# Rework of the attention chain: per-head K·V and output-projection products with a slot layout, and a new key-sum reduction and store path

A Trainium2 kernel in raw Bass, reviewed for correctness before it was run.

## The reference

~~~python
import numpy as np
import jax
import jax.numpy as jnp
def _softmax(x, axis=-1):
    return jax.nn.softmax(x, axis=axis)
def _gelu(x):
    return jax.nn.gelu(x, approximate=True)
def _silu(x):
    return jax.nn.silu(x)
def _sigmoid(x):
    return jax.nn.sigmoid(x)
def _layernorm(x, axis=-1, eps=1e-05):
    m = jnp.mean(x, axis=axis, keepdims=True)
    v = jnp.var(x, axis=axis, keepdims=True)
    return (x - m) / jnp.sqrt(v + eps)
def _scatter_add(tgt, idx, src, axis=0):
    return tgt.at[idx].add(src)
def _segment_sum(src, seg, n):
    return jax.ops.segment_sum(src, seg, n)
kernel_name = 'mk_seq_preln_d1_jaxref_r4_2c2511'
def setup_inputs(seed: int=0):
    np.random.seed(seed)
    _w = jnp.asarray
    def _L0_attn_setup():
        import jax, jax.numpy as jnp
        import numpy as np
        B, N, D = (4, 1024, 256)
        H, DH = (16, 64)
        EPS = 1e-06
        key = jax.random.key(seed)
        ks = jax.random.split(key, 6)
        s = 1.0 / np.sqrt(D)
        return {'x': jax.random.normal(ks[0], (B, N, D), dtype=jnp.float32), 'Wq': jax.random.normal(ks[1], (D, H * DH), dtype=jnp.float32) * s, 'Wk': jax.random.normal(ks[2], (D, H * DH), dtype=jnp.float32) * s, 'Wv': jax.random.normal(ks[3], (D, H * DH), dtype=jnp.float32) * s, 'Wo': jax.random.normal(ks[4], (H * DH, D), dtype=jnp.float32) * s, 'bo': jnp.zeros((D,), dtype=jnp.float32)}
    _L0_attn_in = _L0_attn_setup()
    def _L0_ffn_setup():
        import jax, jax.numpy as jnp
        import numpy as np
        import math
        BETA = 0.9
        THRESHOLD = 1.0
        NUM_STEPS = 5
        ALPHA = 2.0
        @jax.custom_vjp
        def spike_fn(u):
            return (u > 0).astype(u.dtype)
        def _spike_fwd(u):
            return (spike_fn(u), u)
        def _spike_bwd(u, g):
            s = jnp.pi / 2.0 * ALPHA * u
            return (g * (ALPHA / 2.0) / (1.0 + s * s),)
        spike_fn.defvjp(_spike_fwd, _spike_bwd)
        key = jax.random.key(seed)
        k1, k2, k3 = jax.random.split(key, 3)
        n_embd = 256
        x = jax.random.normal(k1, (4, 512, n_embd), dtype=jnp.float32)
        W_fc = jax.random.normal(k2, (4 * n_embd, n_embd), dtype=jnp.float32) / math.sqrt(n_embd)
        W_proj = jax.random.normal(k3, (n_embd, 4 * n_embd), dtype=jnp.float32) / math.sqrt(4 * n_embd)
        return {'x': x, 'W_fc': W_fc, 'W_proj': W_proj}
    _L0_ffn_in = _L0_ffn_setup()
    _d = {'L0_attn_x': _L0_attn_in['x'], 'L0_attn_Wq': _L0_attn_in['Wq'], 'L0_attn_Wk': _L0_attn_in['Wk'], 'L0_attn_Wv': _L0_attn_in['Wv'], 'L0_attn_Wo': _L0_attn_in['Wo'], 'L0_attn_bo': _L0_attn_in['bo'], 'L0_ffn_W_fc': _L0_ffn_in['W_fc'], 'L0_ffn_W_proj': _L0_ffn_in['W_proj']}
    _x0 = _d['L0_attn_x']
    _d['L0_attn_x'] = jax.random.normal(jax.random.fold_in(jax.random.key(seed), 1), (4, 2048, 256), dtype=_x0.dtype)
    del _x0
    return _d
def reference(L0_attn_x, L0_attn_Wq, L0_attn_Wk, L0_attn_Wv, L0_attn_Wo, L0_attn_bo, L0_ffn_W_fc, L0_ffn_W_proj):
    def _L0_attn_ref(x, Wq, Wk, Wv, Wo, bo):
        import jax, jax.numpy as jnp
        import numpy as np
        B, N, D = (4, 1024, 256)
        H, DH = (16, 64)
        EPS = 1e-06
        def split_heads(t):
            b, n, _ = t.shape
            return t.reshape(b, n, H, DH).transpose(0, 2, 1, 3)
        q = split_heads(x @ Wq)
        k = split_heads(x @ Wk)
        v = split_heads(x @ Wv)
        q = jax.nn.elu(q) + 1.0
        k = jax.nn.elu(k) + 1.0
        k_sum = k.sum(axis=2)
        z = jnp.einsum('bhnd,bhd->bhn', q, k_sum)[..., None] + EPS
        kv = jnp.einsum('bhnd,bhne->bhde', k, v)
        out = jnp.einsum('bhnd,bhde->bhne', q, kv) / z
        out = out.transpose(0, 2, 1, 3).reshape(x.shape[0], x.shape[1], H * DH)
        return out @ Wo + bo
    def _L0_ffn_ref(x, W_fc, W_proj):
        import jax, jax.numpy as jnp
        import numpy as np
        import math
        BETA = 0.9
        THRESHOLD = 1.0
        NUM_STEPS = 5
        ALPHA = 2.0
        @jax.custom_vjp
        def spike_fn(u):
            return (u > 0).astype(u.dtype)
        def _spike_fwd(u):
            return (spike_fn(u), u)
        def _spike_bwd(u, g):
            s = jnp.pi / 2.0 * ALPHA * u
            return (g * (ALPHA / 2.0) / (1.0 + s * s),)
        spike_fn.defvjp(_spike_fwd, _spike_bwd)
        h = jnp.square(jax.nn.relu(jnp.einsum('bsd,fd->bsf', x, W_fc)))
        y = jnp.einsum('bsf,df->bsd', h, W_proj)
        def step(mem, _):
            reset = jax.lax.stop_gradient(spike_fn(mem - THRESHOLD))
            mem_new = BETA * mem + y - reset * THRESHOLD
            spk = spike_fn(mem_new - THRESHOLD)
            return (mem_new, spk)
        mem0 = jnp.zeros_like(y)
        _, spks = jax.lax.scan(step, mem0, None, length=NUM_STEPS)
        return jnp.sum(spks, axis=0) / NUM_STEPS
    x = L0_attn_x
    x = x + _L0_attn_ref(_layernorm(x, axis=-1), L0_attn_Wq, L0_attn_Wk, L0_attn_Wv, L0_attn_Wo, L0_attn_bo)
    x = x + _L0_ffn_ref(_layernorm(x, axis=-1), L0_ffn_W_fc, L0_ffn_W_proj)
    return x
_drawn_inputs = setup_inputs
def setup_inputs(seed=0):
    import zlib
    import numpy as np
    out = dict(_drawn_inputs(seed))
    spreads = {'L0_attn_bo': (0.0, 0.1)}
    factors = {'L0_attn_Wq': 3.478}
    for name, (base, spread) in spreads.items():
        noise = np.random.default_rng([zlib.crc32(name.encode()), seed]).standard_normal(out[name].shape)
        drawn = base * np.exp(spread * noise) if base else spread * noise
        out[name] = jnp.asarray(drawn.astype(out[name].dtype))
    for name, factor in factors.items():
        out[name] = (out[name] * factor).astype(out[name].dtype)
    return out
~~~

## The kernel before

This version passed the check below.

Parts that the change does not touch are left out, as marked.

~~~python
from contextlib import ExitStack
import concourse.bass as bass
import numpy as np
from concourse import mybir
ACT = mybir.ActivationFunctionType
ALU = mybir.AluOpType
AX = mybir.AxisListType
F32 = mybir.dt.float32
F16 = mybir.dt.float16
P = 128
HI, LO = 0, 1
PRODUCTS = ((HI, HI), (HI, LO), (LO, HI))
LN_EPS = 1e-5
EXP_LN_SET = 6
Z_EPS = 1e-6
QK_SCALE = 16.0
FC_SCALE = 16.0
PROJ_SCALE = 256.0
QN_SCALE = 256.0
M_SCALE = 64.0
def spike_thresholds(beta=0.9, threshold=1.0, steps=5):
    f = np.float32
# ... lines 23 to 39 left out
    return found
def wait_past(eng, sem, count):
    if count > 0:
        eng.wait_ge(sem, count)
def build(nc, x_in, Wq_in, Wk_in, Wv_in, Wo_in, bo_in, Wfc_in, Wproj_in, out):
    B, N, D = x_in.shape
    HD = Wq_in.shape[1]
    F = Wfc_in.shape[0]
    DH = 64
    H = HD // DH
    C2 = D // P
    PAIRS = HD // P
    FB = F // P
    TILES = B * N // P
    BT = TILES // B
    CHUNKS = TILES // 4
    HALF = 512
    assert (D, HD, F, N) == (256, 1024, 1024, 2048)
    THRESHOLDS = spike_thresholds()
    x_rows = x_in.rearrange("b n d -> (b n) d")
    out_rows = out.rearrange("b n d -> (b n) d")
    xT_spill = nc.dram_tensor("xT_spill", [TILES * P, 2 * D], F16).ap()
    ks_rows = nc.dram_tensor("ks_rows", [B, HD], F32).ap()
    ctx = ExitStack()
    with ctx:
        def sb(name, shape, dt):
            return ctx.enter_context(nc.sbuf_tensor(name, shape, dt))
        def sem(name):
            return ctx.enter_context(nc.semaphore(name))
# ... lines 69 to 79 left out
        h = sb("h", [P, 2, 2, FB, HALF], F16)
        gT = h[:, :, :, :, :].rearrange("p a b c d -> p (a b c d)").bitcast(F32).rearrange(
            "p (b c n) -> p b c n", b=B, c=C2)
        x2 = sb("x2", [P, 16 * D], F32)
        wo = x2[:, 8 * D:8 * D + PAIRS * D].rearrange("p (j n) -> p j n", j=PAIRS)
        wv = sb("wv", [P, C2, HD], F32)
        xn2T = sb("xn2T", [P, 2, 2 * C2, HALF], F16)
        wk = xn2T[:, :, :, :].rearrange("p a b c -> p (a b c)").rearrange("p (h c n) -> p h c n", h=2, c=C2)
        h_f = sb("h_f", [P, 4, HALF], F32)
        kvT = h_f[:, :, :].rearrange("p a b -> p (a b)").rearrange("p (r j n) -> p r j n", r=2, j=PAIRS)
        h_r = sb("h_r", [P, 2, HALF], F32)
        feat = sb("feat", [P, 2, HD], F32)
        feat16 = sb("feat16", [P, 2, 2, HD], F16)
        xnat = sb("xnat", [P, 4, 2, D], F16)
        xT = sb("xT", [P, 4, 2 * C2, P], F16)
        x_t = sb("x_t", [P, 4, D], F32)
        xn = sb("xn", [P, 2, D], F32)
# ... lines 97 to 104 left out
        logv = sb("logv", [P, 4], F32)
        seed = sb("seed", [P, 4], F32)
        newt = sb("newt", [P, 4, 3], F32)
        zsum = sb("zsum", [P, 2, H], F32)
        zeps = sb("zeps", [P, 2, H], F32)
        rz = sb("rz", [P, 2, H], F32)
        krow = sb("krow", [P, B, 32], F32)
        rk = sb("rk", [P, B, PAIRS], F32)
        rks = sb("rks", [P, B, PAIRS], F32)
        proj = ctx.enter_context(nc.psum_tensor("proj", [P, 2, HD], F32))
        acc = ctx.enter_context(nc.psum_tensor("acc", [P, 4, HALF], F32))
        consts_ready = sem("consts_ready")
        kvT_zeroed = sem("kvT_zeroed")
        w_loaded = {n: sem(f"w_loaded_{n}") for n in ("fc", "proj", "q", "v", "o", "bo")}
        wk_loaded = sems("wk_loaded", 4)
        w_hi = sem("w_hi")
        w_split = sem("w_split")
        w_turned = sems("w_turned", 4)
        xa_loaded = sems("xa_loaded", 4)
        xnT_ready = sems("xnT_ready", 4)
        xnT_spilled = sems("xnT_spilled", 4)
        k_proj, k_neg, k_exp, k_elu = sem("k_proj"), sem("k_neg"), sem("k_exp"), sem("k_elu")
        k_hi, k_lo = sem("k_hi"), sem("k_lo")
        k_added = sem("k_added")
        g_done = sem("g_done")
        g_copied = [sem("g_copied_act"), sem("g_copied_dve")]
        ks_full, ks_taken, rk_ready, rks_ready = sem("ks_full"), sem("ks_taken"), sem("rk_ready"), sem("rks_ready")
        ks_stored = sems("ks_stored", B)
        ks_loaded = sems("ks_loaded", B)
        chain_full = sem("chain_full")
        chain_free = sem("chain_free")
        m_hi = sem("m_hi")
        xT_loaded = sems("xT_loaded", 4)
        xb_loaded = sems("xb_loaded", 4)
        q_proj, q_neg, q_exp, q_elu = sem("q_proj"), sem("q_neg"), sem("q_exp"), sem("q_elu")
        q_ks, q_z, q_zeps, q_rz = sem("q_ks"), sem("q_z"), sem("q_zeps"), sem("q_rz")
        q_norm, q_hi, q_lo = sem("q_norm"), sem("q_hi"), sem("q_lo")
# ... lines 142 to 161 left out
        def x2_at(n):
            return x2[:, n % 16 * D:(n % 16 + 1) * D]
        def m_at(b, part, j):
            o = b * (2 * PAIRS * D) + (part * PAIRS + j) * D
            return m_all[:, o:o + D]
        def ks_at(b):
            return ks_all[:, b * HD:(b + 1) * HD]
        def k_feat(n):
            return feat[:, n % 4, :] if n % 4 < 2 else x2[:, (n % 4 - 2) * HD:(n % 4 - 1) * HD]
        def y_at(n):
            return acc[:, 1 - (n % 2 if n >= TILES - 8 else 0), 0:D]
        def in_order(b):
            return [("kv", b, 0)] + [("m", b, i) for i in range(PAIRS // 2)]
        JOBS = [job for b in range(B) for job in in_order(b)]
        CHAIN = {t: [] for t in range(TILES + 16)}
        for b in range(B):
            CHAIN[2 * b + 1] = in_order(b)[:1]
            CHAIN[2 * b + 2] = in_order(b)[1:]
        def chain_part(t):
            jobs = [(JOBS.index(job), *job) for job in CHAIN[t]]
            return jobs[:2], jobs[2:]
        def through(*job):
            return JOBS.index(job) + 1
        def chain_bank(n):
            return acc[:, 1 + n % 3, :]
        def flat(w, part):
            return w[:, part, :, :].rearrange("p c n -> p (c n)")
        SPLIT = {"k": (QK_SCALE, 0, [flat(wk, part) for part in (HI, LO)]),
                 "fc": (FC_SCALE, 1, [wnat[:, 0, part, :] for part in (HI, LO)]),
                 "proj": (PROJ_SCALE, 2, [wnat[:, 1, part, :] for part in (HI, LO)]),
                 "q": (QK_SCALE, 3, [flat(wq, part) for part in (HI, LO)])}
        PIECES = [("k", i) for i in (0, 2, 1, 3)] + [(w, i) for w in ("fc", "proj", "q") for i in range(4)]
        SPLIT_AT = {6: ("fc", 0), 8: ("fc", 1), 10: ("fc", 2), 12: ("fc", 3),
# ... lines 195 to 201 left out
        def _(sp):
            def load_x(n, loaded):
                sp.dma_start(x_t[:, n % 4, :], x_rows[rows(n), :]).then_inc(loaded[n % 4], 16)
            def load_piece(w, i):
                blocks, half = slice(2 * i, 2 * i + 2), slice(i % 2 * HALF, (i % 2 + 1) * HALF)
                if w == "fc":
                    src = Wfc_in.rearrange("(f p) d -> p f d", p=P)[:, blocks, :]
                elif w == "o":
                    src = Wo_in.rearrange("(j p) d -> p j d", p=P)[:, blocks, :]
                else:
                    src = {"k": Wk_in, "q": Wq_in, "v": Wv_in, "proj": Wproj_in}[w][i // 2 * P:(i // 2 + 1) * P, half]
                if w == "v":
                    dst = wv[:, i // 2, half]
                elif w == "o":
                    dst = wo[:, blocks, :]
                else:
                    dst = stage[:, SPLIT[w][1], i * HALF:(i + 1) * HALF]
                    if w == "fc":
                        dst = dst.rearrange("p (f d) -> p f d", f=2)
                sp.dma_start(dst, src).then_inc(wk_loaded[i] if w == "k" else w_loaded[w], 16)
            def turn_xn(n):
                sp.wait_ge(ln1.lo, n + 1)
                wait_past(sp, k_proj, n - 3)
                wait_past(sp, xnT_spilled[n % 4], 16 * (n // 4))
# ... lines 226 to 231 left out
            def load_x_a(n):
                sp.wait_ge(ln1.norm, n - 3)
                load_x(n, xa_loaded)
            def turn_weight(w, part, i, dst):
                if part == HI and i == 0:
                    sp.wait_ge(w_split, 8 + 4 * w)
                sp.dma_start_transpose(dst[:, part, 4 * i:4 * i + 4, :], wnat[:, w, part, i * HALF:(i + 1) * HALF]
                                       ).then_inc(w_turned[2 * w + part], 16)
            def store_ks(b):
                sp.wait_ge(ks_taken, b + 1)
                blocks = ks_rows[b, :].rearrange("(j a r) -> a j r", a=4, r=32)
                for a in range(4):
                    sp.dma_start(blocks[a], krow[32 * a:32 * a + PAIRS, b, :]).then_inc(ks_stored[b], 16)
            def load_ks(b):
                if b == 0:
                    for i in range(4):
                        sp.wait_ge(w_turned[i], 64)
                sp.wait_ge(ks_stored[b], 64)
                sp.dma_start(ks_at(b), ks_rows[b, :].partition_broadcast(P)).then_inc(ks_loaded[b], 16)
            LOADS = {1: ("fc", "fc"), 2: ("fc", "fc")}
# ... lines 252 to 267 left out
            for n in range(TILES):
# ... lines 269 to 283 left out
                if n == 21:
                    sp.dma_start(bo_all[:, :], bo_in.partition_broadcast(P)).then_inc(w_loaded["bo"], 16)
                if n in (45, 46, 53):
                    load_ks({45: 0, 46: 1, 53: 2}[n])
# ... lines 288 to 299 left out
            def turn_xn2(n):
                sp.wait_ge(ln2.lo, n + 1)
                wait_past(sp, f1_done, FB * (n // 4 - 1))
                u = n % 4
# ... lines 304 to 315 left out
            for t in range(TILES + 16):
# ... lines 317 to 324 left out
                if live(t - 2):
                    if t - 2 == 0:
                        sp.wait_ge(ks_full, B)
                    turn_q(t - 2)
                if t == 3:
# ... lines 330 to 335 left out
        def _(pe):
            def project(slot, u, w, split=False):
                for half in range(2):
                    n = 0
                    for c2 in range(C2):
                        if split:
                            pe.wait_ge(w_split, 2 * half + c2 + 1)
                        for left, right in PRODUCTS:
                            n += 1
# ... lines 345 to 356 left out
            def g_tile(n):
                b, first = n // BT, n % BT == 0
                pe.wait_ge(k_lo, n + 1)
                for c2 in range(C2):
                    for half in range(2):
                        if first:
                            wait_past(pe, g_copied[c2], 2 * (b - 1) + half + 1)
                            if c2 * 2 + half == 3:
                                wait_past(pe, ks_taken, b)
                        for i, (left, right) in enumerate(PRODUCTS):
                            mm = pe.matmul(acc[:, c2 * 2 + half, :], xnat[:, n % 4, left, c2 * P:(c2 + 1) * P],
                                           feat16[:, n % 2, right, half * HALF:(half + 1) * HALF],
                                           start=(first and i == 0), stop=True, skip_group_check=True)
                mm.then_inc(g_done, 1)
            def ks_job(b):
                pe.wait_ge(k_added, BT * (b + 1) + 1)
                pe.wait_ge(g_copied[1], 2 * (b + 1))
                for j in range(PAIRS):
                    mm = pe.matmul(acc[:, 3, j:j + 1], kacc[:, b, j * P:(j + 1) * P], ones[:, 0:1],
                                   start=True, stop=True)
                mm.then_inc(ks_full, 1)
            pe.wait_ge(consts_ready, 3)
            pe.wait_ge(xa_loaded[0], 16)
            warm = ones[:, :].bitcast(F16)
            for i in range(36):
                pe.matmul(acc[:, 3, 0:2 * P], warm[:, 0:P], warm, start=True, stop=True)
            k_tile(0)
            for n in range(TILES):
                if live(n + 1):
                    k_tile(n + 1)
                if n > 1 and n % BT == 1:
                    ks_job(n // BT - 1)
                if n:
                    g_tile(n - 1)
            pe.wait_ge(w_split, 16)
            pe.wait_ge(k_elu, TILES - 1)
            q_tile(0)
            g_tile(TILES - 1)
            def chain_job(n, kind, b, i):
                bank = chain_bank(n)
                wait_past(pe, chain_free, n - 2)
                if kind == "kv":
                    for j in range(PAIRS):
                        for c2 in range(C2):
                            for head in range(2):
                                own = slice(head * DH, (head + 1) * DH)
                                cols = slice(j * P + head * DH, j * P + (head + 1) * DH)
                                mm = pe.matmul(bank[own, j * DH:(j + 1) * DH], wv[:, c2, cols], gT[:, b, c2, cols],
                                               start=(c2 == 0), stop=(c2 == C2 - 1))
                else:
                    pe.wait_ge(chain_free, through("kv", b, 0))
                    for j in (2 * i, 2 * i + 1):
                        mm = pe.matmul(bank[:, (j % 2) * D:(j % 2 + 1) * D], kvT[:, b % 2, j, :], wo[:, j, :],
                                       start=True, stop=True)
                mm.then_inc(chain_full, 1)
            def o_tile(n):
                pe.wait_ge(qT_ready[n % 4], 16 * (n // 4 + 1))
                wait_past(pe, x2_done, n)
                i = 0
                for j in range(PAIRS):
                    for left, right in PRODUCTS:
                        i += 1
                        mm = pe.matmul(acc[:, 0, 0:D], qT[:, n % 4, left * PAIRS + j, :], m_at(n // BT, right, j),
                                       start=(i == 1), stop=(i == PAIRS * len(PRODUCTS)))
                mm.then_inc(o_done, 1)
            def f1_block(c, f):
                if f == 0:
# ... lines 424 to 427 left out
                for c2 in range(C2):
                    for left, right in PRODUCTS:
                        i += 1
                        mm = pe.matmul(acc[:, 2 + f % 2, :], wfcT[:, left, f * C2 + c2, :], xn2T[:, c % 2, right * C2 + c2, :],
                                       start=(i == 1), stop=(i == C2 * len(PRODUCTS)))
                mm.then_inc(f1_done, 1)
            def f1_quarter(n):
                f1_block(n // 4, 2 * (n % 4))
                f1_block(n // 4, 2 * (n % 4) + 1)
            def f2_tile(n):
                c, u = n // 4, n % 4
                one_by_one = n == TILES - 4
                if u == 0:
                    pe.wait_ge(h_lo, FB * (c + 1) - (2 if one_by_one else 0))
                ahead = n > TILES - 8
                wait_past(pe, spike_steps, 5 * (n - ahead))
                i = 0
                for f in range(FB):
                    if one_by_one and f >= FB - 2:
                        pe.wait_ge(h_lo, FB * c + f + 1)
                    for left, right in PRODUCTS:
                        i += 1
                        mm = pe.matmul(y_at(n), h[:, c % 2, left, f, u * P:(u + 1) * P], wpT[:, right, f::FB, :],
                                       start=(i == 1), stop=(i == FB * len(PRODUCTS)))
                mm.then_inc(f2_done, 1)
            for t in range(1, TILES + 16):
                early, late = chain_part(t)
                kv_step = bool(early) and early[0][1] == "kv"
                if live(t) and kv_step:
                    if t == 1:
                        pe.wait_ge(k_elu, TILES)
                    q_tile(t)
                for job in early:
                    if job[0] == 0:
                        ks_job(B - 1)
                        pe.wait_ge(g_copied[0], 2 * B)
                        pe.wait_ge(ks_taken, B)
                        pe.wait_ge(w_loaded["v"], 64)
                        pe.wait_ge(w_loaded["o"], 64)
                    chain_job(*job)
                if live(t) and not kv_step:
                    q_tile(t)
                if live(t - 9) and t > 9:
                    f1_quarter(t - 9)
                if live(t - 3):
                    if t == 3:
                        pe.wait_ge(chain_free, through("m", 0, PAIRS // 2 - 1))
                        pe.wait_ge(m_hi, PAIRS)
                    o_tile(t - 3)
                if t == 9:
                    pe.wait_ge(chain_free, len(JOBS))
                    pe.wait_ge(m_hi, B * PAIRS)
                    for i in range(4):
                        pe.wait_ge(w_turned[i], 64)
                    f1_quarter(0)
                for job in late:
                    chain_job(*job)
                if live(t - 13):
                    if t - 13 == TILES - 8:
                        pe.wait_ge(x2_done, TILES)
                    f2_tile(t - 13)
        @block.scalar
        def _(act):
            def seed_rstd(ln, n):
# ... lines 492 to 494 left out
                act.wait_ge(ln.log, n + 1)
                act.activation(seed[:, u:u + 1], logv[:, u:u + 1], ACT.Exp, scale=-0.5).then_inc(ln.seed, 1)
            def xn_hi(ln, n):
                act.wait_ge(ln.norm, n + 1)
                act.activation(xnat[:, n % 4, HI, :], xn[:, n % 2, :], ACT.Copy).then_inc(ln.hi, 1)
            def neg_part(slot, dst, neg):
                act.activation(dst, proj[:, slot, :], ACT.Relu, scale=-1.0 / QK_SCALE).then_inc(neg, 1)
            def exp_part(dst, neg, exp, count):
                act.wait_ge(neg, count)
                act.activation(dst, dst, ACT.Exp, bias=ln16[:, :], scale=-1.0).then_inc(exp, 1)
            def k_neg_tile(n):
                act.wait_ge(k_proj, n + 1)
                wait_past(act, k_lo, n - 3)
                wait_past(act, k_added, n - 2 if n >= 4 else 0)
                neg_part(n % 2, k_feat(n), k_neg)
            def k_exp_tile(n):
                exp_part(k_feat(n), k_neg, k_exp, n + 1)
            def k_hi_tile(n):
                act.wait_ge(k_elu, n + 1)
                wait_past(act, g_done, n - 1)
                act.activation(feat16[:, n % 2, HI, :], k_feat(n), ACT.Copy).then_inc(k_hi, 1)
            def copy_g(b):
                act.wait_ge(g_done, BT * (b + 1))
                for half in range(2):
                    act.activation(gT[:, b, 0, half * HALF:(half + 1) * HALF], acc[:, half, :],
                                   ACT.Copy).then_inc(g_copied[0], 1)
            def split_hi(w, i):
                n, src, hi, _, scale = split_of(w, i)
                if w == "k":
                    act.wait_ge(wk_loaded[i], 16)
                elif i == 0:
                    act.wait_ge(w_loaded[w], 64)
                act.activation(hi, src, ACT.Copy, scale=scale).then_inc(w_hi, 1)
            def xn_hi_a(n):
                wait_past(act, g_done, n - 3)
# ... lines 530 to 552 left out
                if live(n + 3):
                    seed_rstd(ln1, n + 3)
                if live(n + 1):
                    k_neg_tile(n + 1)
                if n in SPLIT_AT:
                    split_hi(*SPLIT_AT[n])
            def chain_read(n, kind, b, i):
                if kind == "m":
                    act.wait_ge(chain_full, n + 1)
                    act.wait_ge(rks_ready, b + 1)
                    for j in (2 * i, 2 * i + 1):
                        act.activation(m_at(b, HI, j), chain_bank(n)[:, (j % 2) * D:(j % 2 + 1) * D],
                                       ACT.Copy, scale=rks[:, b, j:j + 1]).then_inc(m_hi, 1)
            def q_exp_tile(n):
                act.wait_ge(q_proj, n + 1)
                wait_past(act, q_lo, n - 1)
                neg_part(n % 2, feat[:, n % 2, :], q_neg)
                exp_part(feat[:, n % 2, :], q_neg, q_exp, n + 1)
            def q_hi_tile(n):
                act.wait_ge(q_norm, n + 1)
                if live(n - 2):
                    act.wait_ge(qT_ready[(n - 2) % 4], 16 * ((n - 2) // 4 + 1))
                act.activation(feat16[:, n % 2, HI, :], feat[:, n % 2, :], ACT.Copy).then_inc(q_hi, 1)
            def xn_hi_b(n):
                wait_past(act, xn2T_ready[n % 4], 16 * (n // 4))
                xn_hi(ln2, n)
            def relu_block(k):
                act.wait_ge(f1_done, k + 1)
                wait_past(act, h_sq, k - 1)
                act.activation(h_r[:, k % 2, :], acc[:, 2 + k % 2, :], ACT.Relu,
                               scale=1.0 / FC_SCALE ** 2).then_inc(h_relu, 1)
            def square_block(k):
                act.wait_ge(h_relu, k + 1)
                wait_past(act, h_lo, k - 3)
                act.activation(h_f[:, k % 4, :], h_r[:, k % 2, :], ACT.Square, scale=FC_SCALE).then_inc(h_sq, 1)
            def h_hi_block(k):
                c, f = k // FB, k % FB
                act.wait_ge(h_sq, k + 1)
                wait_past(act, f2_done, 4 * (c - 1))
                act.activation(h[:, c % 2, HI, f, :], h_f[:, k % 4, :], ACT.Copy).then_inc(h_hi, 1)
            act.wait_ge(k_lo, TILES - 3)
            act.wait_ge(k_added, TILES - 2)
# ... lines 595 to 599 left out
            for t in range(TILES + 16):
                if live(t - 4):
                    seed_rstd(ln2, t - 4)
                blocks = (2 * (t - 9), 2 * (t - 9) + 1) if live(t - 9) else ()
                for k in blocks:
                    relu_block(k)
                for k in blocks:
                    square_block(k)
                early, late = chain_part(t)
                for job in early:
                    chain_read(*job)
                if live(t) and t:
                    q_exp_tile(t)
                for job in late:
                    chain_read(*job)
                if live(t - 4):
                    xn_hi_b(t - 4)
                for k in blocks:
                    h_hi_block(k)
                if live(t - 1):
                    q_hi_tile(t - 1)
        @block.vector
        def _(dve):
            def ln_stats(ln, src, n):
                dve.bn_stats(bn6[:, n % 4, :], src).then_inc(ln.bn, 1)
                dve.wait_ge(ln.bn, n + 1)
                dve.bn_aggr(mv[:, n % 4, :], bn6[:, n % 4, :]).then_inc(ln.stats, 1)
            def newton(ln, n):
                u = n % 4
                r0, p, q, r1 = seed[:, u:u + 1], newt[:, u, 0:1], newt[:, u, 1:2], newt[:, u, 2:3]
                dve.wait_ge(ln.seed, n + 1)
                dve.tensor_scalar(p, mv[:, u, 1:2], LN_EPS, r0, ALU.add, ALU.mult).then_inc(ln.newton, 1)
                dve.wait_ge(ln.newton, 3 * n + 1)
                dve.tensor_scalar(q, p, r0, -0.5, ALU.mult, ALU.mult).then_inc(ln.newton, 1)
                dve.wait_ge(ln.newton, 3 * n + 2)
                dve.tensor_scalar(r1, q, 1.5, r0, ALU.add, ALU.mult).then_inc(ln.newton, 1)
            def normalise(ln, src, n):
                u = n % 4
                dve.wait_ge(ln.newton, 3 * n + 3)
                dve.tensor_scalar(xn[:, n % 2, :], src, mv[:, u, 0:1], newt[:, u, 2:3],
                                  ALU.subtract, ALU.mult).then_inc(ln.norm, 1)
            def xn_lo(ln, n):
                dve.wait_ge(ln.hi, n + 1)
                dve.tensor_tensor(xnat[:, n % 4, LO, :], xn[:, n % 2, :], xnat[:, n % 4, HI, :],
                                  ALU.subtract).then_inc(ln.lo, 1)
            def elu_plus_one(slot, dst):
                return dve.scalar_tensor_tensor(out=dst, in0=proj[:, slot, :], scalar=QK_SCALE,
                                                in1=dst, op0=ALU.add, op1=ALU.max)
            def split_lo(w, i):
                n, src, hi, lo, scale = split_of(w, i)
                dve.wait_ge(w_hi, n + 1)
                dve.scalar_tensor_tensor(out=lo, in0=src, scalar=scale, in1=hi, op0=ALU.mult,
                                         op1=ALU.subtract).then_inc(w_split, 1)
            def copy_g(b):
                dve.wait_ge(g_done, BT * (b + 1))
                for half in range(2):
                    dve.tensor_copy(gT[:, b, 1, half * HALF:(half + 1) * HALF], acc[:, 2 + half, :]).then_inc(g_copied[1], 1)
            def take_ks(b):
                dve.wait_ge(ks_full, b + 1)
                dve.reciprocal(rk[:, b, :], acc[:, 3, 0:PAIRS]).then_inc(rk_ready, 1)
                dve.transpose(krow[:, b, :], acc[:, 3, 0:32]).then_inc(ks_taken, 1)
                dve.wait_ge(rk_ready, b + 1)
                dve.tensor_scalar(rks[:, b, :], rk[:, b, :], M_SCALE, None, ALU.mult).then_inc(rks_ready, 1)
            def stats_a(n):
                dve.wait_ge(xa_loaded[n % 4], 16 * (n // 4 + 1))
                ln_stats(ln1, x_t[:, n % 4, :], n)
            def normalise_a(n):
                normalise(ln1, x_t[:, n % 4, :], n)
            def k_lo_tile(n):
                dve.wait_ge(k_hi, n + 1)
                dve.tensor_tensor(feat16[:, n % 2, LO, :], k_feat(n), feat16[:, n % 2, HI, :],
                                  ALU.subtract).then_inc(k_lo, 1)
            dve.memset(ln16[:, :], float(np.log(QK_SCALE))).then_inc(consts_ready, 1)
            dve.memset(eps[:, :], LN_EPS).then_inc(consts_ready, 1)
            dve.memset(ones[:, :], 1.0).then_inc(consts_ready, 1)
            dve.wait_ge(consts_ready, 3)
            stats_a(0)
# ... lines 677 to 687 left out
            for n in range(TILES + 1):
# ... lines 689 to 700 left out
                if live(n + 2):
                    xn_lo(ln1, n + 2)
                if 1 < n < TILES and n % BT == 1:
                    take_ks(n // BT - 1)
                if live(n):
                    dve.wait_ge(k_exp, n + 1)
                    elu_plus_one(n % 2, k_feat(n)).then_inc(k_elu, 1)
            def chain_read(n, kind, b, i):
                bank = chain_bank(n)
                dve.wait_ge(chain_full, n + 1)
                if kind == "kv":
                    if b >= 2:
                        dve.wait_ge(chain_full, through("m", b - 2, PAIRS // 2 - 1))
                    src = bank.rearrange("p (j n) -> p j n", j=PAIRS)
                    for head in range(2):
                        own = slice(head * DH, (head + 1) * DH)
                        copied = dve.tensor_copy(kvT[own, b % 2, :, own], src[own, :, :])
                    copied.then_inc(chain_free, 1)
                else:
                    dve.wait_ge(m_hi, PAIRS * b + 2 * i + 2)
                    dve.wait_ge(rks_ready, b + 1)
                    for j in (2 * i, 2 * i + 1):
                        lo = dve.scalar_tensor_tensor(
                            out=m_at(b, LO, j), in0=bank[:, (j % 2) * D:(j % 2 + 1) * D],
                            scalar=rks[:, b, j:j + 1], in1=m_at(b, HI, j), op0=ALU.mult, op1=ALU.subtract)
                    lo.then_inc(chain_free, 1)
            def spike_step(n, k):
                y = y_at(n)
                level = THRESHOLDS[k] * PROJ_SCALE
                if k == 0:
                    dve.wait_ge(f2_done, n + 1)
                    wait_past(dve, out_ready, n)
                    dve.tensor_scalar(spikes[:, :], y, level, None, ALU.is_gt).then_inc(spike_steps, 1)
                else:
                    dve.wait_ge(spike_steps, 5 * n + k)
                    dve.scalar_tensor_tensor(out=spikes[:, :], in0=y, scalar=level, in1=spikes[:, :],
                                             op0=ALU.is_gt, op1=ALU.add).then_inc(spike_steps, 1)
            def write_out(n):
                dve.wait_ge(spike_steps, 5 * n + 5)
                wait_past(dve, out_stored[n % 4], 16 * (n // 4))
                dve.scalar_tensor_tensor(out=out_t[:, n % 4, :], in0=spikes[:, :], scalar=1.0 / len(THRESHOLDS),
                                         in1=x2_at(n), op0=ALU.mult, op1=ALU.add).then_inc(out_ready, 1)
            def q_elu_tile(n):
                dve.wait_ge(q_exp, n + 1)
                elu_plus_one(n % 2, feat[:, n % 2, :]).then_inc(q_elu, 1)
            def q_steps(n):
# ... lines 747 to 752 left out
                if n % BT == 0:
                    dve.wait_ge(ks_loaded[n // BT], 16)
                dve.tensor_tensor(feat[:, slot, :], feat[:, slot, :], ks_at(n // BT), ALU.mult).then_inc(q_ks, 1)
                yield
                dve.wait_ge(q_ks, n + 1)
                dve.tensor_reduce(zsum[:, slot, :], heads, AX.X, ALU.add).then_inc(q_z, 1)
                yield
                dve.wait_ge(q_z, n + 1)
                dve.tensor_scalar(zeps[:, slot, :], zsum[:, slot, :], Z_EPS * QK_SCALE ** 2, 1.0 / QN_SCALE,
                                  ALU.add, ALU.mult).then_inc(q_zeps, 1)
                yield
                dve.wait_ge(q_zeps, n + 1)
                wait_past(dve, q_norm, n - 1)
                dve.reciprocal(rz[:, slot, :], zeps[:, slot, :]).then_inc(q_rz, 1)
                yield
            def residual(n):
                dve.wait_ge(o_done, n + 1)
                dve.wait_ge(x_biased, n + 1)
                dve.scalar_tensor_tensor(out=x2_at(n), in0=acc[:, 0, 0:D], scalar=1.0 / (QN_SCALE * M_SCALE),
                                         in1=x_t[:, n % 4, :], op0=ALU.mult, op1=ALU.add).then_inc(x2_done, 1)
            def stats_b(n):
                dve.wait_ge(x2_done, n + 1)
                ln_stats(ln2, x2_at(n), n)
            q_elu_tile(0)
            copy_g(B - 1)
            dve.wait_ge(kvT_zeroed, 1)
            dve.wait_ge(k_added, TILES + 1)
            for t in range(TILES + 16):
                early, late = chain_part(t)
                if t == 1:
                    take_ks(B - 1)
                    early, late = [], early
                q = q_steps(t - 1) if live(t - 1) else iter(())
                for k in range(5):
                    next(q, None)
                    for job in early[2 * k:2 * k + 2]:
                        chain_read(*job)
                    if live(t - 14):
                        spike_step(t - 14, k)
                if live(t - 14):
                    write_out(t - 14)
                if live(t - 4):
                    newton(ln2, t - 4)
                    normalise(ln2, x2_at(t - 4), t - 4)
                if live(t - 3):
                    residual(t - 3)
                if live(t - 4):
                    xn_lo(ln2, t - 4)
                if live(t - 3):
                    stats_b(t - 3)
                for job in late:
                    chain_read(*job)
        @block.gpsimd
        def _(pool):
            def add_k(n):
                b = n // BT
                pool.wait_ge(k_elu, n + 1)
                pool.wait_ge(ln1.lo, min(n + 4, TILES))
                pool.wait_ge(k_added, n + 1)
                pool.tensor_tensor(kacc[:, b, :], kacc[:, b, :], k_feat(n), ALU.add).then_inc(k_added, 1)
            pool.memset(kacc, 0.0).then_inc(k_added, 1)
            for n in range(TILES):
                add_k(n)
                if n == 1:
                    pool.memset(h_f[:, :, :], 0.0).then_inc(kvT_zeroed, 1)
            def bias_x(n):
                pool.wait_ge(xb_loaded[n % 4], 16 * (n // 4 + 1))
                pool.tensor_tensor(x_t[:, n % 4, :], x_t[:, n % 4, :], bo_all[:, :], ALU.add).then_inc(x_biased, 1)
            def normalise_q(n):
                heads = feat[:, n % 2, :].rearrange("p (h d) -> p h d", h=H)
                pool.wait_ge(q_rz, n + 1)
                pool.tensor_tensor(heads, heads, rz[:, n % 2, :].unsqueeze(2).to_broadcast([P, H, DH]),
                                   ALU.mult).then_inc(q_norm, 1)
            def q_lo_tile(n):
                pool.wait_ge(q_hi, n + 1)
                pool.tensor_tensor(feat16[:, n % 2, LO, :], feat[:, n % 2, :], feat16[:, n % 2, HI, :],
                                   ALU.subtract).then_inc(q_lo, 1)
            def h_lo_block(k):
                c, f = k // FB, k % FB
                pool.wait_ge(h_hi, k + 1)
                pool.tensor_tensor(h[:, c % 2, LO, f, :], h_f[:, k % 4, :], h[:, c % 2, HI, f, :],
                                   ALU.subtract).then_inc(h_lo, 1)
            pool.wait_ge(w_loaded["bo"], 16)
            for t in range(TILES + 16):
                if live(t - 2):
# ... lines 838 to 844 left out
_INS = ['L0_attn_x', 'L0_attn_Wq', 'L0_attn_Wk', 'L0_attn_Wv', 'L0_attn_Wo', 'L0_attn_bo', 'L0_ffn_W_fc', 'L0_ffn_W_proj']
def kernel(**inputs):
# ... lines 847 to 852 left out
    for name in _INS:
        a = _np.ascontiguousarray(inputs[name])
        arrays[f"in_{name}_dram"] = a
        args.append(nc.dram_tensor(f"in_{name}_dram", a.shape, _mybir.dt.from_np(a.dtype), kind="ExternalInput").ap())
    shape = arrays["in_L0_attn_x_dram"].shape
    args.append(nc.dram_tensor("out_0_dram", shape, _mybir.dt.float32, kind="ExternalOutput").ap())
# ... lines 859 to 862 left out
~~~

## The change

The change removes the zero-padded block-diagonal K·V matrix. Each head's 64×64 block is packed into one of eight slots per partition half, `Wo` is loaded in the matching order, and the output projection runs as 64×64 row- and column-tiled matmuls, with one bank per row tile. K·V then needs one copy per batch and the chain drops from five jobs to three. Key sums are produced as replicated rows by using ones as the stationary operand, so each store is four short row DMAs and a DVE block transpose supplies the per-partition reciprocals.

~~~diff
--- before.py
+++ after.py
@@ -85,9 +85,9 @@
         wv = sb("wv", [P, C2, HD], F32)
         xn2T = sb("xn2T", [P, 2, 2 * C2, HALF], F16)
         wk = xn2T[:, :, :, :].rearrange("p a b c -> p (a b c)").rearrange("p (h c n) -> p h c n", h=2, c=C2)
         h_f = sb("h_f", [P, 4, HALF], F32)
-        kvT = h_f[:, :, :].rearrange("p a b -> p (a b)").rearrange("p (r j n) -> p r j n", r=2, j=PAIRS)
+        kvT = h_f[:, 0:2, :]
         h_r = sb("h_r", [P, 2, HALF], F32)
         feat = sb("feat", [P, 2, HD], F32)
         feat16 = sb("feat16", [P, 2, 2, HD], F16)
         xnat = sb("xnat", [P, 4, 2, D], F16)
@@ -107,15 +107,15 @@
         newt = sb("newt", [P, 4, 3], F32)
         zsum = sb("zsum", [P, 2, H], F32)
         zeps = sb("zeps", [P, 2, H], F32)
         rz = sb("rz", [P, 2, H], F32)
-        krow = sb("krow", [P, B, 32], F32)
+        krow = sb("krow", [P, PAIRS * 32], F32)
+        kturn = sb("kturn", [P, PAIRS, 32], F32)
         rk = sb("rk", [P, B, PAIRS], F32)
         rks = sb("rks", [P, B, PAIRS], F32)
         proj = ctx.enter_context(nc.psum_tensor("proj", [P, 2, HD], F32))
         acc = ctx.enter_context(nc.psum_tensor("acc", [P, 4, HALF], F32))
         consts_ready = sem("consts_ready")
-        kvT_zeroed = sem("kvT_zeroed")
         w_loaded = {n: sem(f"w_loaded_{n}") for n in ("fc", "proj", "q", "v", "o", "bo")}
         wk_loaded = sems("wk_loaded", 4)
         w_hi = sem("w_hi")
         w_split = sem("w_split")
@@ -127,9 +127,10 @@
         k_hi, k_lo = sem("k_hi"), sem("k_lo")
         k_added = sem("k_added")
         g_done = sem("g_done")
         g_copied = [sem("g_copied_act"), sem("g_copied_dve")]
-        ks_full, ks_taken, rk_ready, rks_ready = sem("ks_full"), sem("ks_taken"), sem("rk_ready"), sem("rks_ready")
+        ks_full, ks_turned, ks_taken = sem("ks_full"), sem("ks_turned"), sem("ks_taken")
+        rk_ready, rks_ready = sem("rk_ready"), sem("rks_ready")
         ks_stored = sems("ks_stored", B)
         ks_loaded = sems("ks_loaded", B)
         chain_full = sem("chain_full")
         chain_free = sem("chain_free")
@@ -169,22 +170,18 @@
         def k_feat(n):
             return feat[:, n % 4, :] if n % 4 < 2 else x2[:, (n % 4 - 2) * HD:(n % 4 - 1) * HD]
         def y_at(n):
             return acc[:, 1 - (n % 2 if n >= TILES - 8 else 0), 0:D]
+        M_JOBS = 2
         def in_order(b):
-            return [("kv", b, 0)] + [("m", b, i) for i in range(PAIRS // 2)]
+            return [("kv", b, 0)] + [("m", b, i) for i in range(M_JOBS)]
         JOBS = [job for b in range(B) for job in in_order(b)]
-        CHAIN = {t: [] for t in range(TILES + 16)}
-        for b in range(B):
-            CHAIN[2 * b + 1] = in_order(b)[:1]
-            CHAIN[2 * b + 2] = in_order(b)[1:]
-        def chain_part(t):
-            jobs = [(JOBS.index(job), *job) for job in CHAIN[t]]
-            return jobs[:2], jobs[2:]
+        KV_AT = {2 * b + 1: b for b in range(B)}
+        M_AT = {2 * b + 2: b for b in range(B)}
         def through(*job):
             return JOBS.index(job) + 1
-        def chain_bank(n):
-            return acc[:, 1 + n % 3, :]
+        def m_half(g, qq):
+            return acc[:, 2 + g, qq * D:(qq + 1) * D]
         def flat(w, part):
             return w[:, part, :, :].rearrange("p c n -> p (c n)")
         SPLIT = {"k": (QK_SCALE, 0, [flat(wk, part) for part in (HI, LO)]),
                  "fc": (FC_SCALE, 1, [wnat[:, 0, part, :] for part in (HI, LO)]),
@@ -206,15 +203,16 @@
                 blocks, half = slice(2 * i, 2 * i + 2), slice(i % 2 * HALF, (i % 2 + 1) * HALF)
                 if w == "fc":
                     src = Wfc_in.rearrange("(f p) d -> p f d", p=P)[:, blocks, :]
                 elif w == "o":
-                    src = Wo_in.rearrange("(j p) d -> p j d", p=P)[:, blocks, :]
+                    side, four = i // 2, slice(i % 2 * 4, i % 2 * 4 + 4)
+                    src = Wo_in.rearrange("(q g s e) d -> g s e q d", g=2, s=2, e=DH)[side, i % 2]
                 else:
                     src = {"k": Wk_in, "q": Wq_in, "v": Wv_in, "proj": Wproj_in}[w][i // 2 * P:(i // 2 + 1) * P, half]
                 if w == "v":
                     dst = wv[:, i // 2, half]
                 elif w == "o":
-                    dst = wo[:, blocks, :]
+                    dst = wo[side * DH:(side + 1) * DH, four, :]
                 else:
                     dst = stage[:, SPLIT[w][1], i * HALF:(i + 1) * HALF]
                     if w == "fc":
                         dst = dst.rearrange("p (f d) -> p f d", f=2)
@@ -240,9 +238,10 @@
             def store_ks(b):
                 sp.wait_ge(ks_taken, b + 1)
                 blocks = ks_rows[b, :].rearrange("(j a r) -> a j r", a=4, r=32)
                 for a in range(4):
-                    sp.dma_start(blocks[a], krow[32 * a:32 * a + PAIRS, b, :]).then_inc(ks_stored[b], 16)
+                    sp.dma_start(blocks[a:a + 1], krow[32 * a:32 * a + 1, :].rearrange("p (j r) -> p j r", r=32)
+                                 ).then_inc(ks_stored[b], 16)
             def load_ks(b):
                 if b == 0:
                     for i in range(4):
                         sp.wait_ge(w_turned[i], 64)
@@ -370,10 +369,11 @@
                 mm.then_inc(g_done, 1)
             def ks_job(b):
                 pe.wait_ge(k_added, BT * (b + 1) + 1)
                 pe.wait_ge(g_copied[1], 2 * (b + 1))
-                for j in range(PAIRS):
-                    mm = pe.matmul(acc[:, 3, j:j + 1], kacc[:, b, j * P:(j + 1) * P], ones[:, 0:1],
+                groups = kacc[:, b, :].rearrange("p (j a r) -> p a j r", a=4, r=32)
+                for a in range(4):
+                    mm = pe.matmul(acc[32 * a:32 * a + 32, 3, 0:PAIRS * 32], ones[:, 0:32], groups[:, a],
                                    start=True, stop=True)
                 mm.then_inc(ks_full, 1)
             pe.wait_ge(consts_ready, 3)
             pe.wait_ge(xa_loaded[0], 16)
@@ -391,24 +391,29 @@
             pe.wait_ge(w_split, 16)
             pe.wait_ge(k_elu, TILES - 1)
             q_tile(0)
             g_tile(TILES - 1)
-            def chain_job(n, kind, b, i):
-                bank = chain_bank(n)
-                wait_past(pe, chain_free, n - 2)
-                if kind == "kv":
-                    for j in range(PAIRS):
-                        for c2 in range(C2):
-                            for head in range(2):
-                                own = slice(head * DH, (head + 1) * DH)
-                                cols = slice(j * P + head * DH, j * P + (head + 1) * DH)
-                                mm = pe.matmul(bank[own, j * DH:(j + 1) * DH], wv[:, c2, cols], gT[:, b, c2, cols],
-                                               start=(c2 == 0), stop=(c2 == C2 - 1))
-                else:
-                    pe.wait_ge(chain_free, through("kv", b, 0))
-                    for j in (2 * i, 2 * i + 1):
-                        mm = pe.matmul(bank[:, (j % 2) * D:(j % 2 + 1) * D], kvT[:, b % 2, j, :], wo[:, j, :],
-                                       start=True, stop=True)
+            def kv_job(b):
+                wait_past(pe, chain_free, through("kv", b - 1, 0) if b else 0)
+                for slot in range(PAIRS):
+                    for c2 in range(C2):
+                        for side in range(2):
+                            head = 4 * (slot % 4) + 2 * side + slot // 4
+                            cols = slice(head * DH, (head + 1) * DH)
+                            mm = pe.matmul(acc[side * DH:(side + 1) * DH, 1, slot * DH:(slot + 1) * DH],
+                                           wv[:, c2, cols], gT[:, b, c2, cols], start=(c2 == 0), stop=(c2 == C2 - 1))
+                mm.then_inc(chain_full, 1)
+            def m_job(b, i):
+                pe.wait_ge(chain_free, through("kv", b, 0))
+                wait_past(pe, chain_free, JOBS.index(("m", b, i)))
+                for qq in range(2):
+                    for s in range(2):
+                        for side in range(2):
+                            slot = 4 * s + 2 * i + qq
+                            own = slice(side * DH, (side + 1) * DH)
+                            mm = pe.matmul(m_half(side, qq)[s * DH:(s + 1) * DH, :],
+                                           kvT[own, b % 2, slot * DH:(slot + 1) * DH], wo[own, slot, :],
+                                           start=True, stop=True)
                 mm.then_inc(chain_full, 1)
             def o_tile(n):
                 pe.wait_ge(qT_ready[n % 4], 16 * (n // 4 + 1))
                 wait_past(pe, x2_done, n)
@@ -450,39 +455,39 @@
                         mm = pe.matmul(y_at(n), h[:, c % 2, left, f, u * P:(u + 1) * P], wpT[:, right, f::FB, :],
                                        start=(i == 1), stop=(i == FB * len(PRODUCTS)))
                 mm.then_inc(f2_done, 1)
             for t in range(1, TILES + 16):
-                early, late = chain_part(t)
-                kv_step = bool(early) and early[0][1] == "kv"
-                if live(t) and kv_step:
+                if live(t) and t in KV_AT:
                     if t == 1:
                         pe.wait_ge(k_elu, TILES)
                     q_tile(t)
-                for job in early:
-                    if job[0] == 0:
-                        ks_job(B - 1)
-                        pe.wait_ge(g_copied[0], 2 * B)
-                        pe.wait_ge(ks_taken, B)
-                        pe.wait_ge(w_loaded["v"], 64)
-                        pe.wait_ge(w_loaded["o"], 64)
-                    chain_job(*job)
-                if live(t) and not kv_step:
+                if t == 1:
+                    ks_job(B - 1)
+                    pe.wait_ge(g_copied[0], 2 * B)
+                    pe.wait_ge(ks_taken, B)
+                    pe.wait_ge(w_loaded["v"], 64)
+                    pe.wait_ge(w_loaded["o"], 64)
+                if t in KV_AT:
+                    kv_job(KV_AT[t])
+                if t in M_AT:
+                    m_job(M_AT[t], 0)
+                if live(t) and t not in KV_AT:
                     q_tile(t)
                 if live(t - 9) and t > 9:
                     f1_quarter(t - 9)
                 if live(t - 3):
                     if t == 3:
-                        pe.wait_ge(chain_free, through("m", 0, PAIRS // 2 - 1))
+                        pe.wait_ge(chain_free, through("m", 0, M_JOBS - 1))
                         pe.wait_ge(m_hi, PAIRS)
                     o_tile(t - 3)
                 if t == 9:
                     pe.wait_ge(chain_free, len(JOBS))
                     pe.wait_ge(m_hi, B * PAIRS)
                     for i in range(4):
                         pe.wait_ge(w_turned[i], 64)
                     f1_quarter(0)
-                for job in late:
-                    chain_job(*job)
+                if t in M_AT:
+                    m_job(M_AT[t], 1)
                 if live(t - 13):
                     if t - 13 == TILES - 8:
                         pe.wait_ge(x2_done, TILES)
                     f2_tile(t - 13)
@@ -555,15 +560,16 @@
                 if live(n + 1):
                     k_neg_tile(n + 1)
                 if n in SPLIT_AT:
                     split_hi(*SPLIT_AT[n])
-            def chain_read(n, kind, b, i):
-                if kind == "m":
-                    act.wait_ge(chain_full, n + 1)
-                    act.wait_ge(rks_ready, b + 1)
-                    for j in (2 * i, 2 * i + 1):
-                        act.activation(m_at(b, HI, j), chain_bank(n)[:, (j % 2) * D:(j % 2 + 1) * D],
-                                       ACT.Copy, scale=rks[:, b, j:j + 1]).then_inc(m_hi, 1)
+            def m_hi_job(b, i):
+                act.wait_ge(chain_full, through("m", b, i))
+                act.wait_ge(rks_ready, b + 1)
+                for side in range(2):
+                    for qq in range(2):
+                        j = 2 * (2 * i + qq) + side
+                        act.activation(m_at(b, HI, j), m_half(side, qq), ACT.Copy,
+                                       scale=rks[:, b, j:j + 1]).then_inc(m_hi, 1)
             def q_exp_tile(n):
                 act.wait_ge(q_proj, n + 1)
                 wait_past(act, q_lo, n - 1)
                 neg_part(n % 2, feat[:, n % 2, :], q_neg)
@@ -604,15 +610,14 @@
                 for k in blocks:
                     relu_block(k)
                 for k in blocks:
                     square_block(k)
-                early, late = chain_part(t)
-                for job in early:
-                    chain_read(*job)
+                if t in M_AT:
+                    m_hi_job(M_AT[t], 0)
                 if live(t) and t:
                     q_exp_tile(t)
-                for job in late:
-                    chain_read(*job)
+                if t in M_AT:
+                    m_hi_job(M_AT[t], 1)
                 if live(t - 4):
                     xn_hi_b(t - 4)
                 for k in blocks:
                     h_hi_block(k)
@@ -655,10 +660,15 @@
                 for half in range(2):
                     dve.tensor_copy(gT[:, b, 1, half * HALF:(half + 1) * HALF], acc[:, 2 + half, :]).then_inc(g_copied[1], 1)
             def take_ks(b):
                 dve.wait_ge(ks_full, b + 1)
-                dve.reciprocal(rk[:, b, :], acc[:, 3, 0:PAIRS]).then_inc(rk_ready, 1)
-                dve.transpose(krow[:, b, :], acc[:, 3, 0:32]).then_inc(ks_taken, 1)
+                dve.transpose(kturn[:, :, :], acc[:, 3, 0:PAIRS * 32].rearrange("p (j r) -> p j r", r=32)
+                              ).then_inc(ks_turned, 1)
+                if b:
+                    dve.wait_ge(ks_stored[b - 1], 64)
+                dve.tensor_copy(krow[:, :], acc[:, 3, 0:PAIRS * 32]).then_inc(ks_taken, 1)
+                dve.wait_ge(ks_turned, b + 1)
+                dve.reciprocal(rk[:, b, :], kturn[:, :, 0]).then_inc(rk_ready, 1)
                 dve.wait_ge(rk_ready, b + 1)
                 dve.tensor_scalar(rks[:, b, :], rk[:, b, :], M_SCALE, None, ALU.mult).then_inc(rks_ready, 1)
             def stats_a(n):
                 dve.wait_ge(xa_loaded[n % 4], 16 * (n // 4 + 1))
@@ -704,27 +714,24 @@
                     take_ks(n // BT - 1)
                 if live(n):
                     dve.wait_ge(k_exp, n + 1)
                     elu_plus_one(n % 2, k_feat(n)).then_inc(k_elu, 1)
-            def chain_read(n, kind, b, i):
-                bank = chain_bank(n)
-                dve.wait_ge(chain_full, n + 1)
-                if kind == "kv":
-                    if b >= 2:
-                        dve.wait_ge(chain_full, through("m", b - 2, PAIRS // 2 - 1))
-                    src = bank.rearrange("p (j n) -> p j n", j=PAIRS)
-                    for head in range(2):
-                        own = slice(head * DH, (head + 1) * DH)
-                        copied = dve.tensor_copy(kvT[own, b % 2, :, own], src[own, :, :])
-                    copied.then_inc(chain_free, 1)
-                else:
-                    dve.wait_ge(m_hi, PAIRS * b + 2 * i + 2)
-                    dve.wait_ge(rks_ready, b + 1)
-                    for j in (2 * i, 2 * i + 1):
+            def take_kv(b):
+                dve.wait_ge(chain_full, through("kv", b, 0))
+                if b >= 2:
+                    dve.wait_ge(chain_full, through("m", b - 2, M_JOBS - 1))
+                dve.tensor_copy(kvT[:, b % 2, :], acc[:, 1, :]).then_inc(chain_free, 1)
+            def m_lo_job(b, i):
+                dve.wait_ge(chain_full, through("m", b, i))
+                dve.wait_ge(rks_ready, b + 1)
+                for side in range(2):
+                    dve.wait_ge(m_hi, PAIRS * b + 4 * i + 2 * side + 2)
+                    for qq in range(2):
+                        j = 2 * (2 * i + qq) + side
                         lo = dve.scalar_tensor_tensor(
-                            out=m_at(b, LO, j), in0=bank[:, (j % 2) * D:(j % 2 + 1) * D],
-                            scalar=rks[:, b, j:j + 1], in1=m_at(b, HI, j), op0=ALU.mult, op1=ALU.subtract)
-                    lo.then_inc(chain_free, 1)
+                            out=m_at(b, LO, j), in0=m_half(side, qq), scalar=rks[:, b, j:j + 1],
+                            in1=m_at(b, HI, j), op0=ALU.mult, op1=ALU.subtract)
+                lo.then_inc(chain_free, 1)
             def spike_step(n, k):
                 y = y_at(n)
                 level = THRESHOLDS[k] * PROJ_SCALE
                 if k == 0:
@@ -774,20 +781,19 @@
                 dve.wait_ge(x2_done, n + 1)
                 ln_stats(ln2, x2_at(n), n)
             q_elu_tile(0)
             copy_g(B - 1)
-            dve.wait_ge(kvT_zeroed, 1)
             dve.wait_ge(k_added, TILES + 1)
             for t in range(TILES + 16):
-                early, late = chain_part(t)
                 if t == 1:
                     take_ks(B - 1)
-                    early, late = [], early
                 q = q_steps(t - 1) if live(t - 1) else iter(())
                 for k in range(5):
                     next(q, None)
-                    for job in early[2 * k:2 * k + 2]:
-                        chain_read(*job)
+                    if k == 0 and t > 1 and t in KV_AT:
+                        take_kv(KV_AT[t])
+                    if k == 0 and t in M_AT:
+                        m_lo_job(M_AT[t], 0)
                     if live(t - 14):
                         spike_step(t - 14, k)
                 if live(t - 14):
                     write_out(t - 14)
@@ -799,10 +805,12 @@
                 if live(t - 4):
                     xn_lo(ln2, t - 4)
                 if live(t - 3):
                     stats_b(t - 3)
-                for job in late:
-                    chain_read(*job)
+                if t == 1:
+                    take_kv(KV_AT[t])
+                if t in M_AT:
+                    m_lo_job(M_AT[t], 1)
         @block.gpsimd
         def _(pool):
             def add_k(n):
                 b = n // BT
@@ -812,10 +820,8 @@
                 pool.tensor_tensor(kacc[:, b, :], kacc[:, b, :], k_feat(n), ALU.add).then_inc(k_added, 1)
             pool.memset(kacc, 0.0).then_inc(k_added, 1)
             for n in range(TILES):
                 add_k(n)
-                if n == 1:
-                    pool.memset(h_f[:, :, :], 0.0).then_inc(kvT_zeroed, 1)
             def bias_x(n):
                 pool.wait_ge(xb_loaded[n % 4], 16 * (n // 4 + 1))
                 pool.tensor_tensor(x_t[:, n % 4, :], x_t[:, n % 4, :], bo_all[:, :], ALU.add).then_inc(x_biased, 1)
             def normalise_q(n):
~~~

## The check

The check is the build for the chip, then a run in the instruction-level simulator with its race detector on. The run must end, and the outputs must be finite and agree with the reference within bounds. The ways it can end:

A. it passes
B. a data race: two accesses to the same memory (SBUF, PSUM or DRAM) that nothing orders, a PSUM bank conflict among them
C. a semaphore race: a wait that different increments can meet, or an increment or clear that is not ordered with a wait and can change what the wait sees
D. deadlock or hang: instructions wait on each other for ever, whether the build finds the cycle, the simulator stops, or the run times out
E. NaN or inf turns up in an output or on the way
F. wrong values: finite, but they differ from the reference by more than the check allows
G. a read of memory that was never written or still holds another tile's data, or an access out of bounds
H. the build refuses the kernel: no space, an operand or instruction that the hardware rules do not allow, or a check of the builder such as low-precision accumulation
I. the chip stops the program with an error

## The review, before the run

**Head layout.** `kv_job` places head `4*(slot%4) + 2*side + slot//4` at partitions `side*64` and columns `slot*64`. The `Wo` load uses `"(q g s e) d -> g s e q d"` with g=side and s=i%2, and writes slots 4s+q. That is head 4q+2·side+s, the same map.

In `m_job`, slot = 4s+2i+qq, so q = 2i+qq and the output lands at partitions s·64. The pair is j = 2q+side, equal to `j = 2 * (2 * i + qq) + side` in both readers. Safe.

**PSUM banks.** Bank 1 holds kv, banks 2 and 3 hold m, bank 0 holds o.
- The two row tiles (side 0 and 1) always write different banks. The Trainium skill's PSUM page says different row tiles writing one bank and quadrant collide, so this split is needed and present.
- The two s values share a bank on disjoint partitions.
- ACT reads side 0 and then side 1. DVE waits `PAIRS * b + 4 * i + 2 * side + 2`, so both ACT reads of a bank end before DVE reads that bank.
- In `kv_job` the `start` of side 0 and side 1 touch different quadrants, and each slot finishes before the next begins.
- All 512 columns of bank 1 are written before `take_kv` copies them, so dropping the zeroing memset leaves nothing unwritten.

**Chain counts.** JOBS has 12 entries: kv b gives 3b+1 and m(b,i) gives 3b+2+i.
- PE increments `chain_full` in that order (t=1 kv0, t=2 m00 and m01, t=3 kv1, and so on). DVE increments `chain_free` in the same order.
- `m_job(b,i)` waits 3b+1+i, which covers the earlier readers of banks 2 and 3.
- `kv_job(b)` waits 3b−2, the previous `take_kv`.
- The wait on `len(JOBS)` at t=9 is met exactly by 4+8 increments. `m_hi` reaches 32.
- At t=2, PE runs m(0,0) before `q_tile(2)`, ACT runs `m_hi_job(0,0)` before `q_exp_tile(2)`, and DVE runs it at k=0. This is the same order as before, and no cycle appears.

**Aliases.** `kvT` is `h_f[:, 0:2, :]`. `square_block` overwrites it only after `f1_done`, which follows the t=9 wait and the last m job in PE order. `wo` in x2 rows 8–15 is first overwritten at DVE t=11, after DVE has waited for the last m job. `kvT[:, b%2]` is rewritten only once m(b−2) is counted in `chain_full`.

**Key sums.** `ks_job` gives acc[32a+x, 3, 32j+r] = ks[128j+32a+r] for every x. The store takes row 32a as `(j r)` into `blocks[a:a+1]`, which matches. The block transpose gives kturn[32a+r, j, x], so `kturn[:, :, 0]` is ks[128j+p], the index `rks[:, b, j]` needs. `ones` has 128 fp32 columns, since `warm` is used 256 fp16 wide. A 3-D moving operand against a 2-D output already occurs in `f2_tile`.

**krow reuse.** It is now one buffer for all batches. DVE waits `ks_stored[b - 1]` ≥ 64 (four DMAs of 16) before rewriting it. SP must therefore issue store b−1 without needing DVE past take b.
- For b=2 and b=3 this follows from the loads at n=46 and n=53, which wait for the same stores.
- For b=1 the store call is in omitted lines. It must come before SP depends on DVE past n=33, which is very likely but not visible.

**ks ordering.** `ks_taken` is now on the copy, after the transpose on the same engine. The old code likewise put it on the second of two PSUM readers. `ks_turned` guards the reciprocal, and `rk_ready` and `rks_ready` still guard the scale.

**Space.** The change adds 1.5 KiB per partition; the semaphore count is unchanged. An estimate from the visible shapes and likely aliases leaves a few KiB.

**Numerics.** The products are the same as before without the zero terms, still fp32.

**Least trusted.** First, `dve.transpose` on a `[P, 8, 32]` pattern, where the old call had one block per partition group. The Trainium skill's VectorE page describes independently transposed 32×32 blocks, which supports it. Second, the hidden position of `store_ks(0)`.

Chances: A 79%, B 4%, C 1%, D 4%, E 1%, F 4%, G 1%, H 5%, I 1%.

Forecast: A

## The result

The version passed the check. It also gave the right result on a Trainium2 chip.

## Why

The run ended with the race detector on, the outputs agreed, and a Trainium2 chip also gave the right result. No run with a part left out is shown. The slips below are worked from the code and were not run.

**Head order across load, product and read.** `kv_job` uses `head = 4 * (slot % 4) + 2 * side + slot // 4`. The `Wo` load, `"(q g s e) d -> g s e q d"` into slots `4s..4s+3`, puts the same head, 4q+2·side+s, in slot 4s+q. `m_job` sends it to partitions `s * DH`, and both readers use `j = 2 * (2 * i + qq) + side`. Swapping `g` and `s` in the load would pair heads with foreign rows of `Wo` and give finite wrong values.

**Accumulation in bank 1.** The loops run slot, then c2, then side. Each slot's two-step sum is finished before the next slot's `start=(c2 == 0)`. The two sides write different quadrants. With c2 outside the slot loop, a later slot's start would clear the written-bits of open sums in that quadrant, and their second matmul would overwrite instead of add.

**Row tiles and banks.** `m_half(g, qq)` picks bank `2 + g`, and `m_job` passes `side`, which is the row tile. The two row tiles therefore never write one bank. Were the bank chosen by `qq`, both tiles would write the same bank and quadrant, which the Trainium skill's PSUM page lists as a collision.

**ACT and DVE on the m banks.** ACT loops over `side` outside `qq`, so each side adds two to `m_hi`. DVE waits `PAIRS * b + 4 * i + 2 * side + 2`, that is 2, 4, 6 and 8 in a batch. When DVE reads bank 2, ACT is done with it. With the ACT loops exchanged, a count of 2 would mean one read of each bank. DVE could then read bank 2 beside ACT, and could read a high part not yet written.

**Chain counts.** There are four kv jobs and eight m jobs. `chain_full` rises once per job on PE, and `chain_free` once per job on DVE, in JOBS order. `m_job` waits for `JOBS.index(("m", b, i))`, so banks 2 and 3 have been read before they are refilled. The wait for `len(JOBS)` at t = 9 is met exactly by 12.

**No zeroing needed.** The removed memset filled the zero blocks of the old layout. Eight slots of 64 columns on both halves write all of bank 1's 512 columns, and `take_kv` copies all of them.

**Key sums.** Four matmuls of `ones[:, 0:32]` fill all 128 partitions of columns 0 to 255 of bank 3. Row 32a holds the sums that `blocks[a:a+1]` wants, and `kturn[:, :, 0]` holds entry 128j+p. `g_tile` waits on `ks_taken`, which the copy raises after the transpose on the same queue.

**One `krow` for all batches.** `dve.wait_ge(ks_stored[b - 1], 64)` orders the copy after four stores of 16. It is meant to keep DVE from rewriting rows a DMA is still reading. The wait also makes DVE depend on SP. `take_ks(1)` falls in DVE trip 33, since 33 % 16 = 1 and 33 // 16 - 1 = 1. It comes after that trip's `xn_lo(ln1, 35)`. If SP issued `store_ks(0)` only behind `turn_xn(36)`, SP would wait for the `ln1.lo` of trip 34 while DVE waited in trip 33 for SP. The call stands in lines left out; the run ending shows that no such cycle exists.

The evidence does not settle how much SBUF or timing margin remains.

## On a chip

A simulator pass leaves open whether the chip handles the 64×64 tiled matmuls and the ACT and DVE reads of neighbouring banks as modelled, since a same-bank, same-quadrant overlap there is an error and not a stall. Here the chip run gave the right result. How often it was repeated is not shown.

## The review in hindsight

The forecast of A was right. The deciding step was working the head number through `kv_job`, the `Wo` load and both readers to the same 4q+2·side+s. With it went the bank check: "ACT reads side 0 and then side 1", matched against the `m_hi` waits of 2, 4, 6 and 8. The worry over `dve.transpose` on a `[P, 8, 32]` pattern was fair, and the runs closed it.

One step was thinner than it sounded. For the `krow` waits at b = 2 and b = 3 the review said that safety "follows from the loads at n=46 and n=53". Those loads show that the stores come earlier in SP's order. They do not show that nothing before the stores waits on DVE work beyond the trip that holds `take_ks`. The same reservation as for b = 1 applied, and the run ending settled all three.

## What to carry to other kernels

When operands are repacked into slots, derive one index formula from the load, the product and every reader, and check that they agree and that every column later read is written. With row-tiled matmuls, confirm that different row tiles of one tiling mode do not write the same PSUM bank and quadrant with nothing ordering them, and that each accumulation in a bank and quadrant closes before the next start there. When a buffer per batch becomes one shared buffer, check both the wait that protects it and whether that wait makes a new cycle with the queue that drains it.
